# A change to a kernel

A Trainium2 kernel in raw Bass. Each change is traced through the code before it is run; then its result is given, and at the end why.

## The inputs

The reference program's inputs, by name, type and shape:

~~~text
L0_attn_x: float32 [8, 512, 128]
L0_attn_ln_g: float32 [128]
L0_attn_ln_b: float32 [128]
L0_attn_w_qkv: float32 [128, 384]
L0_attn_b_qkv: float32 [384]
L0_attn_w_rel: float32 [8, 16]
L0_attn_w_out: float32 [128, 128]
L0_attn_b_out: float32 [128]
L0_ffn_router_w: float32 [8, 128]
L0_ffn_W1: float32 [8, 128, 512]
L0_ffn_b1: float32 [8, 512]
L0_ffn_W2: float32 [8, 512, 128]
L0_ffn_b2: float32 [8, 128]
L1_attn_W_B: float32 [128, 128]
L1_attn_b_B: float32 [128]
L1_attn_W_C: float32 [128, 128]
L1_attn_b_C: float32 [128]
L1_attn_W_dt1: float32 [128, 32]
L1_attn_b_dt1: float32 [32]
L1_attn_W_dt2: float32 [32, 128]
L1_attn_b_dt2: float32 [128]
L1_attn_omega_base: float32 [128]
L1_attn_D: float32 [128]
L1_attn_W_out: float32 [128, 128]
L1_attn_b_out: float32 [128]
L1_ffn_gate_w: float32 [16, 128]
L1_ffn_w1: float32 [16, 128, 64]
L1_ffn_w2: float32 [16, 64, 128]
L1_ffn_w3: float32 [16, 128, 64]
L1_ffn_ws1: float32 [128, 128]
L1_ffn_ws2: float32 [128, 128]
L1_ffn_ws3: float32 [128, 128]
L2_attn_wq: float32 [128, 64]
L2_attn_bq: float32 [64]
L2_attn_wk: float32 [128, 64]
L2_attn_bk: float32 [64]
L2_attn_wv: float32 [128, 64]
L2_attn_bv: float32 [64]
L2_attn_wo: float32 [64, 128]
L2_attn_bo: float32 [128]
L2_ffn_Wg: float32 [128, 8]
L2_ffn_bg: float32 [8]
L2_ffn_W1: float32 [8, 128, 128]
L2_ffn_b1: float32 [8, 128]
L2_ffn_W2: float32 [8, 128, 128]
L2_ffn_b2: float32 [8, 128]
L3_attn_u: float32 [128, 16]
L3_attn_v: float32 [128, 16]
L3_attn_decay_logit: float32 [16]
L3_attn_alpha_logit: float32 [16]
L3_attn_k_base_gate_logit: float32 []
L3_attn_k_base_kernel: float32 [4]
L3_attn_proj_w: float32 [128, 128]
L3_attn_proj_b: float32 [128]
L3_attn_norm1_w: float32 [128]
L3_attn_norm2_w: float32 [128]
L3_attn_mlp_w1: float32 [128, 512]
L3_attn_mlp_b1: float32 [512]
L3_attn_mlp_w2: float32 [512, 128]
L3_attn_mlp_b2: float32 [128]
L3_ffn_wg: float32 [128, 8]
L3_ffn_W: float32 [8, 128, 128]
L3_ffn_b: float32 [8, 128]
~~~

## The kernel

This version passes the check below. Parts that the changes do not touch are left out, as marked.

~~~python
import numpy as np
import concourse.bass as bass
from concourse import mybir
from contextlib import ExitStack
FP = mybir.dt.float32
BF = mybir.dt.bfloat16
I32 = mybir.dt.int32
ACT = mybir.ActivationFunctionType
ALU = mybir.AluOpType
AX = mybir.AxisListType
B, S, D = 8, 512, 128
P = 128
# ... lines 13 to 15 left out
class Net:
    def __init__(self, nc, ctx):
# ... lines 18 to 22 left out
        self.ident = sb("ident", [P, P])
# ... lines 24 to 26 left out
class Scope:
# ... lines 28 to 30 left out
    def sb(self, name, shape, dt=FP):
        return self.ctx.enter_context(self.nc.sbuf_tensor(f"{self.tag}_{name}", shape, dt))
    def ps(self, name, shape=(P, 512), dt=FP):
        return self.ctx.enter_context(self.nc.psum_tensor(f"{self.tag}_{name}", list(shape), dt))
    def sem(self, name):
        handle = self.nc.alloc_semaphore(name=f"{self.tag}_{name}")
# ... lines 37 to 46 left out
def normalise_and_route(nc, net, tag, w, r, tables, kept, prefetch, fetched):
    with ExitStack() as ctx:
# ... lines 49 to 60 left out
        l_done, lT_done = p.sem("l_done"), p.sem("lT_done")
        g_done, lg_done = p.sem("g_done"), p.sem("lg_done")
        block = ctx.enter_context(nc.Block())
        n_loaded = 16
        def wait(eng, sem, n):
            if n > 0:
                eng.wait_ge(sem, n)
        def side_by_side(*stages):
            for c in range(-3, B):
                for f, k in stages:
                    if 0 <= c + k < B:
                        f(c + k)
        @block.sync
        def _(sp):
            sp.dma_start(wt[:, :], w).then_inc(loaded, 16)
            for dst, src in prefetch:
                sp.dma_start(dst, src).then_inc(fetched, 16)
            for c in range(B):
                sp.wait_ge(xn_done, c + 1)
                sp.dma_start(kept.rearrange("(t p) d -> p t d", p=P)[:, TC * c:TC * (c + 1), :],
                             xn[c][:, :, :]).then_inc(rows_kept, 16)
            sp.wait_ge(rows_kept, 16 * B)
        @block.gpsimd
        def _(pool):
            tables.fill(r, made)
        @block.vector
        def _(v):
            v.wait_ge(std_done, 1)
            nc.vector.reciprocal(net.rstd[:, :], std[:, :])
            v.drain()
            def norm(c):
                for k in range(TC):
                    t = TC * c + k
                    last = nc.vector.tensor_scalar(xn[c][:, k, :], net.x[:, t, :], net.stat[:, t, 0:1],
                                                   net.rstd[:, t:t + 1], ALU.subtract, ALU.mult)
                last.then_inc(xn_done, 1)
            def take_logits(c):
                v.wait_ge(g_done, c + 1)
                nc.vector.tensor_copy(lg[:, TC * c:TC * c + TC, :], gps[c % 2][:, :, :]).then_inc(lg_done, 1)
            side_by_side((norm, 3), (take_logits, 0))
            v.wait_ge(made, 1)
            v.drain()
            first_best(nc, v, r.lg, r.m, r.eq, r.idx, r.oh, r.iota, E)
            nc.vector.tensor_tensor(sh[:, :, :], r.lg[:, :, :], bcast(r.m[:, :], E), ALU.subtract).then_inc(shifted, 1)
            v.wait_ge(exped, 1)
            nc.vector.tensor_reduce(r.idx[:, :], sh[:, :, :], AX.X, ALU.add)
            v.drain()
            nc.vector.reciprocal(r.prob[:, :], r.idx[:, :])
        @block.tensor
        def _(pe):
            pe.wait_ge(loaded, n_loaded)
            def turn(c):
                pe.wait_ge(xn_done, c + 1)
                wait(pe, xT_done, c - 1)
                for k in range(TC):
                    last = nc.tensor.transpose(tps[c % 2][:, k * P:(k + 1) * P], xn[c][:, k, :], net.ident[:, :])
                last.then_inc(t_done, 1)
            def logits(c):
                pe.wait_ge(xT_done, c + 1)
                wait(pe, lT_done, c - 1)
                nc.tensor.matmul(lps[c % 2][0:E, :], wt[:, :], net.xT[:, c * S:(c + 1) * S],
                                 start=True, stop=True).then_inc(l_done, 1)
            def turn_logits(c):
                pe.wait_ge(lT_done, c + 1)
                wait(pe, lg_done, c - 1)
                for k in range(TC):
                    last = nc.tensor.transpose(gps[c % 2][:, k, :], lT[c % 2][:, k * P:(k + 1) * P], net.ident[0:E, 0:E])
                last.then_inc(g_done, 1)
            side_by_side((turn, 2), (logits, 1), (turn_logits, 0))
        @block.scalar
        def _(act):
            nc.scalar.activation(std[:, :], net.stat[:, :, 1], ACT.Sqrt, bias=net.epst[:, 0:1]).then_inc(std_done, 1)
            act.wait_ge(loaded, n_loaded)
            def copy_tokens(c):
                act.wait_ge(t_done, c + 1)
                nc.scalar.activation(net.xT[:, c * S:(c + 1) * S], tps[c % 2][:, :], ACT.Copy).then_inc(xT_done, 1)
            def copy_logits(c):
                act.wait_ge(l_done, c + 1)
                wait(act, g_done, c - 1)
                nc.scalar.activation(lT[c % 2][:, :], lps[c % 2][0:E, :], ACT.Copy).then_inc(lT_done, 1)
# ... lines 141 to 146 stand in the diff
    nc.vector.tensor_reduce(m[:, :], lg[:, :, :], AX.X, ALU.max)
    v.drain()
    nc.vector.tensor_tensor(eq[:, :, :], lg[:, :, :], bcast(m[:, :], E), ALU.is_equal)
    v.drain()
    nc.vector.scalar_tensor_tensor(eq[:, :, :], eq[:, :, :], float(-E), iota[:, :, :], ALU.mult, ALU.add)
    v.drain()
    nc.vector.tensor_reduce(idx[:, :], eq[:, :, :], AX.X, ALU.min)
    v.drain()
    return nc.vector.tensor_tensor(onehot[:, :, :], eq[:, :, :], bcast(idx[:, :], E), ALU.is_equal)
class Router:
    def __init__(self, nc, ctx, tag, E):
        p = Scope(nc, ctx, tag)
        self.E = E
        self.lg, self.eq, self.oh = p.sb("lg", [P, NT, E]), p.sb("eq", [P, NT, E]), p.sb("onehot", [P, NT, E])
        self.gate, self.iota = p.sb("gate", [P, NT, E]), p.sb("iota", [P, NT, E])
        self.m, self.idx, self.prob = p.sb("m", [P, NT]), p.sb("idx", [P, NT]), p.sb("prob", [P, NT])
def over_tiles(v, n):
    return v.unsqueeze(1).to_broadcast([v.shape[0], n, v.shape[1]])
class RouteTables:
    ROUNDS, K = 14, 4
    def __init__(self, nc, ctx, n_tiles):
        p = Scope(nc, ctx, "m0t")
        self.nc, self.n_tiles = nc, n_tiles
        self.tri, self.filled = p.sb("tri", [P, P]), p.sem("filled")
        self.step, self.tile, self.number = p.sb("step", [P, NT]), p.sb("tile", [P, n_tiles]), p.sb("number", [P, NT])
        self.slot, self.part = p.sb("slot", [P, P]), p.sb("part", [P, 1])
        self.digit, self.steps = p.sb("digit", [P, self.K]), p.sb("steps", [P, self.ROUNDS, self.K])
    def fill(self, r, made):
        pool, io = self.nc.gpsimd, dict(allow_small_or_imprecise_dtypes=True)
        pool.memset(self.tri[:, :], 1.0).then_inc(self.filled, 1)
        pool.iota(r.iota[:, :, :], pattern=[[0, NT], [1, r.E]], base=0, channel_multiplier=0, **io)
        pool.iota(self.step[:, :], pattern=[[P, NT]], base=0, channel_multiplier=0, **io)
        pool.iota(self.tile[:, :], pattern=[[1, self.n_tiles]], base=0, channel_multiplier=0, **io)
        pool.iota(self.slot[:, :], pattern=[[1, P]], base=0, channel_multiplier=0, **io)
        pool.iota(self.part[:, :], pattern=[[0, 1]], base=0, channel_multiplier=1, **io)
        pool.iota(self.number[:, :], pattern=[[1, NT]], base=0, channel_multiplier=0, **io)
        pool.iota(self.digit[:, :], pattern=[[1, self.K]], base=0, channel_multiplier=0, **io)
        for i in range(self.ROUNDS):
            pool.memset(self.steps[:, i, :], 0.5 / 4 ** i)
        pool.wait_ge(self.filled, 1)
        pool.affine_select(out=self.tri[:, :], in_=self.tri[:, :], compare_op=ALU.is_ge, fill=0.0,
                           base=-1, pattern=[[1, P]], channel_multiplier=-1).then_inc(made, 1)
def prefix_steps(nc, p, E, net, tri):
    tot, scan = p.sb("tot", [P, NT, E]), p.sb("scan", [P, NT, E])
    wps, tps = p.ps("wps", [P, NT, E]), p.ps("tps", [P, NT, E])
    mask_ready, counted = p.sem("mask_ready"), p.sem("counted")
    def on_tensor(pe, mask):
        pe.wait_ge(mask_ready, 1)
        flat = mask.rearrange("p t e -> p (t e)")
        nc.tensor.matmul(wps[:, :, :].rearrange("p t e -> p (t e)"), tri[:, :], flat, start=True, stop=True)
        nc.tensor.matmul(tps[:, :, :].rearrange("p t e -> p (t e)"), net.ones[:, :], flat,
                         start=True, stop=True).then_inc(counted, 1)
    def on_vector(v, loc, total=None):
        v.drain()
        v.sem_inc(mask_ready, 1)
        v.wait_ge(counted, 1)
        nc.vector.tensor_copy(tot[:, :, :], tps[:, :, :])
        v.drain()
        for e in range(E):
            nc.vector.tensor_tensor_scan(scan[:, :, e], net.ones[:, 0:NT], tot[:, :, e], 0.0, ALU.mult, ALU.add)
        v.drain()
        if total is not None:
            nc.vector.tensor_copy(total, scan[:, NT - 1, :])
            v.drain()
        nc.vector.tensor_tensor(scan[:, :, :], scan[:, :, :], tot[:, :, :], ALU.subtract)
        v.drain()
        nc.vector.tensor_tensor(loc, scan[:, :, :], wps[:, :, :], ALU.add)
        v.drain()
    return on_tensor, on_vector
def capacity_by_probability(nc, net, r, cap, tag, ahead, tables):
    E, TH = r.E, P // r.E
    rounds, K, digit = tables.ROUNDS, tables.K, tables.digit
    with ExitStack() as ctx:
        p = Scope(nc, ctx, tag + "_cap")
        key, cmp, loc = p.sb("key", [P, NT, E]), p.sb("cmp", [P, NT, E]), p.sb("loc", [P, NT, E])
        own, same = p.sb("own", [P, E]), p.sb("same", [P, TH, E])
        kT, gtT, eqT = p.sb("kT", [P, 2 * P]), p.sb("gtT", [P, 2 * P]), p.sb("eqT", [P, 2 * P])
        over = [p.sb(f"over{k}", [P, 2 * P]) for k in range(1, K)]
        jump, cand = p.sb("jump", [P, K]), p.sb("cand", [P, K])
        part, passed, t = p.sb("part", [P, K - 1]), p.sb("passed", [P, K - 1]), p.sb("t", [P, 1])
# ... lines 227 to 239 left out
        def _(sp):
# ... lines 241 to 244 left out
        def _(pe):
            pe.wait_ge(key_ready, 1)
            for h in range(2):
                last = nc.tensor.transpose(kps[:, h * P:(h + 1) * P], flat(key)[:, h * P:(h + 1) * P], net.ident[:, :])
# ... lines 249 to 255 left out
            for m, ps in ((gtT, gps), (eqT, eps)):
                for h in range(2):
                    last = nc.tensor.transpose(ps[:, h * P:(h + 1) * P], m[:, h * P:(h + 1) * P], net.ident[:, :])
# ... lines 259 to 261 left out
        def _(v):
# ... lines 263 to 265 left out
            nc.vector.tensor_reduce(own[:, :], net.ident[:, :].rearrange("p (t e) -> p e t", e=E), AX.X, ALU.add).then_inc(own_done, 1)
# ... lines 267 to 327 left out
def relative_attention(nc, net, d):
# ... lines 329 to 343 left out
    with ExitStack() as ctx:
# ... lines 345 to 410 left out
        before = mps_before()
# ... lines 412 to 442 left out
        def _(sp):
# ... lines 444 to 493 left out
        def _(pool):
# ... lines 495 to 524 left out
            nc.gpsimd.memset(net.ident[:, :], 0.0).then_inc(zeroed, 1)
            nc.gpsimd.memset(tiny[:, :], LN_EPS * LN_EPS).then_inc(zeroed, 1)
            pool.wait_ge(zeroed, 1)
            nc.gpsimd.affine_select(out=net.ident[:, :], in_=net.ident[:, :], compare_op=ALU.not_equal, fill=1.0,
# ... lines 529 to 561 left out
        def _(pe):
# ... lines 563 to 582 left out
            def turn_maxima(u):
                n = SLOTS * u + NS
                pe.wait_ge(a_used, NS * (u + 1))
                nc.tensor.transpose(aps[n % 3][0:NS, 0:P], nm[u % 2][:, :], net.ident[:, :]).then_inc(a_ready, 1)
# ... lines 587 to 602 left out
            def turn_outputs(u):
                pe.wait_ge(ot_copied, u + 1)
                claim("outputs", u)
                for q in range(TC):
                    last = nc.tensor.transpose(mps[:, q * P:(q + 1) * P], OT[u % 2][:, q * P:(q + 1) * P], net.ident[:, :])
                last.then_inc(ott_done, 1)
            def turn_sequence(b):
                pe.wait_ge(o_done, NG * (b + 1))
                claim("sequence", b)
                for q in range(TC):
                    last = nc.tensor.transpose(mps[:, q * P:(q + 1) * P], O[:, q, :], net.ident[:, :])
# ... lines 614 to 621 left out
            def turn_tokens(c, to):
                pe.wait_ge(xn_done, c + 1)
                for k in range(TC):
                    last = nc.tensor.transpose(to[:, k * P:(k + 1) * P], xn[c % 2][:, k, :], net.ident[:, :])
# ... lines 626 to 697 left out
        def _(act):
# ... lines 699 to 776 left out
        def _(v):
# ... lines 778 to 868 left out
def slots_by_expert(nc, net, gate, E, tables, expert_of, token, place):
# ... lines 870 to 872 left out
    with ExitStack() as ctx:
# ... lines 874 to 889 left out
        def _(pe):
# ... lines 891 to 899 left out
        def _(v):
# ... lines 901 to 949 left out
def tiles_by_expert(nc, net, N, expert_of, token, weights, F, fetched, n_fetched, xs, ys):
# ... lines 951 to 954 left out
    with ExitStack() as ctx:
# ... lines 956 to 959 left out
        xps, hps, yps = ([p.ps(f"{n}{i}") for i in range(2)] for n in ("xps", "hps", "yps"))
# ... lines 961 to 970 left out
        def _(sp):
# ... lines 972 to 977 left out
        def _(pool):
# ... lines 979 to 985 left out
        def _(pe):
            def turn(t):
                pe.wait_ge(x_loaded[t % NX], 16 * (t // NX + 1))
                wait(pe, xT_done, t - 1)
                nc.tensor.transpose(xps[t % 2][:, 0:P], x[t % NX][:, :], net.ident[:, :]).then_inc(x_turned, 1)
# ... lines 991 to 998 left out
            def down(t):
                wait(pe, y_done, t - 1)
                for f in range(nf):
                    pe.wait_ge(h_done, nf * t + f + 1)
                    last = nc.tensor.matmul(yps[t % 2][:, 0:D], hT[t % 2][:, f, :],
# ... lines 1004 to 1016 left out
        def _(act):
# ... lines 1018 to 1026 left out
        def _(v):
# ... lines 1028 to 1036 left out
            def output(t):
# ... lines 1038 to 1040 left out
                nc.vector.tensor_tensor(y[t % NB][:, :], yps[t % 2][:, 0:D], ws[t % 3][:, B2:B2 + D], ALU.add).then_inc(y_done, 1)
# ... lines 1042 to 1076 left out
class MemoryWeights:
    def __init__(self, nc, ctx, d):
# ... lines 1079 to 1081 left out
        E, _, I = f("w1").shape
# ... lines 1083 to 1101 left out
def memory_and_swiglu(nc, net, d, mw, place, ys):
# ... lines 1103 to 1105 left out
    E, _, I = f("w1").shape
    GROUPS, KEEP, TOP = 4, 2, 4
# ... lines 1108 to 1114 left out
    with ExitStack() as ctx:
# ... lines 1116 to 1138 left out
        yps, ops, bps, cps = p.ps("yps", [P, TC, D]), p.ps("ops"), p.ps("bps"), p.ps("cps")
# ... lines 1140 to 1145 left out
        W1_turned, W1T_done, W12_ready, W12_done = (p.sem(n) for n in ("W1_turned", "W1T_done", "W12_ready", "W12_done"))
# ... lines 1147 to 1157 left out
        here = lambda c: 0 <= c < B
# ... lines 1159 to 1164 left out
        def _(sp):
# ... lines 1166 to 1176 left out
        def _(pool):
# ... lines 1178 to 1206 left out
            nc.gpsimd.tensor_scalar(Dg[:, :], net.ident[:, :], Dc[:, :], None, ALU.mult).then_inc(diag, 1)
            fetch_back(0)
            for s in steps:
                for j in range(NW):
                    if here(s):
                        inner_units(s, j)
                if here(s + 6):
                    first_normal(s + 6)
                if 1 <= s + 9 < B:
                    fetch_back(s + 9)
        @block.tensor
        def _(pe):
            def up(c, j):
                u = NW * c + j
                if j == 0:
                    pe.wait_ge(xT2_done, min(c + 2, B))
                    pe.wait_ge(z_read, min(c + 5, B))
                    pe.wait_ge(shifted, min(c + 2, B))
                wait(pe, a_done, u - 1)
                nc.tensor.matmul(up_a[u % 2][:, :], w1[:, expert(j), :], net.xT[:, c * S:(c + 1) * S], start=True, stop=True)
                wait(pe, t_done, u - 1)
                nc.tensor.matmul(up_b[u % 2][:, :], w3[:, expert(j), :], net.xT[:, c * S:(c + 1) * S],
                                 start=True, stop=True).then_inc(up_done, 1)
            def down(c, k):
                if k == 0:
                    pe.wait_ge(h_done, NW * (c + 1))
                    wait(pe, y_added, c)
                for j in range(NW):
                    last = nc.tensor.matmul(yps[:, k, :], h[c % 2][:, j, k * P:(k + 1) * P], w2[:, expert(j), :],
                                            start=(j == 0), stop=(j == NW - 1))
                if k == TC - 1:
                    last.then_inc(y_done, 1)
            def outer(c):
                pe.wait_ge(r_done, c + 1)
                wait(pe, o_added, c)
                wait(pe, gT_done, c - 1)
                for q in range(TC):
                    tok = slice(q * P, (q + 1) * P)
                    nc.tensor.matmul(ops[:, tok], r[c % 2][:, tok], Wo[:, :], start=True, stop=False)
                    last = nc.tensor.matmul(ops[:, tok], net.xT[:, c * S + q * P:c * S + (q + 1) * P], Dg[:, :],
                                            start=False, stop=True)
                last.then_inc(o_done, 1)
            def turn_gates(c):
                pe.wait_ge(gate_done, c + 1)
                pe.wait_ge(o_added, min(c + 2, B))
                for k in range(TC):
                    last = nc.tensor.transpose(ops[0:E, k * P:(k + 1) * P], gate[:, TC * c + k, :], net.ident[:, :])
                last.then_inc(turned, 1)
            def turn_first(c):
                pe.wait_ge(xn1_done, c + 1)
                wait(pe, xT1_done, c)
                for k in range(TC):
                    last = nc.tensor.transpose(up_a[0][:, k * P:(k + 1) * P], xn1[c % 2][:, k, :], net.ident[:, :])
                last.then_inc(x1_turned, 1)
            def turn_second(c):
                pe.wait_ge(xn2_done, c + 1)
                wait(pe, xT2_done, c)
                for k in range(TC):
                    last = nc.tensor.transpose(up_a[1][:, k * P:(k + 1) * P], xn2[c % 2][:, k, :], net.ident[:, :])
                last.then_inc(x2_turned, 1)
            def steps_of_time(c):
                pe.wait_ge(xT1_done, c + 1)
                wait(pe, z_read, c)
                if c == 0:
                    pe.wait_ge(W12_done, 2)
                nc.tensor.matmul(up_b[0][:, :], W12[:, :], net.xT[:, c * S:(c + 1) * S], start=True, stop=True).then_inc(z_ready, 1)
            def join_tables():
                nc.tensor.transpose(yps[0:T1, 0, :], W1[:, :], net.ident[:, :]).then_inc(W1_turned, 1)
                pe.wait_ge(W1T_done, 1)
                nc.tensor.matmul(yps[:, 1, :], W1T[:, :], W2[:, :], start=True, stop=True)
                nc.tensor.matmul(yps[:, 2, 0:8], W2[:, :], b1[:, :].to_broadcast([T1, 8]), start=True, stop=True).then_inc(W12_ready, 1)
            def logits(c):
                pe.wait_ge(xT2_done, c + 1)
                wait(pe, shifted, c)
                for k in range(TC):
                    last = nc.tensor.matmul(up_b[1][:, k * E:(k + 1) * E], net.xT[:, c * S + k * P:c * S + (k + 1) * P],
                                            gw[:, :], start=True, stop=True)
                last.then_inc(lg_ready, 1)
            def input_gates(c):
                wait(pe, r_done, c)
                nc.tensor.matmul(bps[:, :], WB[:, :], net.xT[:, c * S:(c + 1) * S], start=True, stop=True)
# ... lines 1288 to 1293 stand in the diff
                        up(s, j)
                    if s >= 0 and here(s + 1) and j == MID:
# ... lines 1296 to 1301 stand in the diff
                    pe.wait_ge(t_done, NW * (s + 1))
                if s < 0 and here(s + 5):
                    steps_of_time(s + 5)
                if s >= 0 and here(s + 2):
                    turn_second(s + 2)
                if s >= 0 and here(s + 5):
                    steps_of_time(s + 5)
                if s >= 0 and here(s + 4):
                    input_gates(s + 4)
                if s >= 0 and here(s + 3):
                    outer(s + 3)
                if s < 0 and here(s + 2):
                    turn_second(s + 2)
                if here(s + 2):
                    logits(s + 2)
# ... lines 1317 to 1322 stand in the diff
                if here(s):
                    for k in range(TC):
                        down(s, k)
        @block.scalar
        def _(act):
            def silu(c, j):
                u = NW * c + j
                act.wait_ge(up_done, u + 1)
                wait(act, h_done, u - 2)
                nc.scalar.activation(sl[u % 3][:, :], up_a[u % 2][:, :], ACT.Silu).then_inc(a_done, 1)
            def keep_gates(c):
                act.wait_ge(turned, c + 1)
                wait(act, kept[c % 2], 16 * (c // 2))
                nc.scalar.activation(gT[c % 2][:, :], ops[0:E, :], ACT.Copy).then_inc(gT_done, 1)
            def second_normal(c):
                act.wait_ge(rstd2_done, c + 1)
                wait(act, x2_turned, c - 1)
                for k in range(TC):
                    tile = TC * c + k
                    last = nc.scalar.activation(xn2[c % 2][:, k, :], net.x[:, tile, :], ACT.Identity,
                                                scale=rstd2[:, tile:tile + 1], bias=moved[:, tile:tile + 1])
                last.then_inc(xn2_done, 1)
            def copy_first(c):
                act.wait_ge(x1_turned, c + 1)
                nc.scalar.activation(net.xT[:, c * S:(c + 1) * S], up_a[0][:, :], ACT.Copy).then_inc(xT1_done, 1)
            def copy_second(c):
                act.wait_ge(x2_turned, c + 1)
                nc.scalar.activation(net.xT[:, c * S:(c + 1) * S], up_a[1][:, :], ACT.Copy).then_inc(xT2_done, 1)
            def softplus_parts(c):
                act.wait_ge(z_ready, c + 1)
                wait(act, phi_done, c - 1)
                nc.scalar.activation(rz[c % 2][:, :], up_b[0][:, :], ACT.Relu, bias=b12[:, :])
                act.drain()
                nc.scalar.activation(az[:, :], up_b[0][:, :], ACT.Abs, bias=b12[:, :]).then_inc(z_read, 1)
            def softplus_exp(c):
                act.drain()
                nc.scalar.activation(az[:, :], az[:, :], ACT.Exp, scale=-1.0)
            def gate_exponentials(c):
                act.wait_ge(shifted, c + 1)
                nc.scalar.activation(scores[c % 2][:, :, :], scores[c % 2][:, :, :], ACT.Exp).then_inc(exped, 1)
            def softplus_log(c):
                act.drain()
                nc.scalar.activation(l[c % 2][:, :], az[:, :], ACT.Ln, bias=1.0).then_inc(sp_done, 1)
            def trig(c):
                act.wait_ge(phi_done, c + 1)
                wait(act, r_done, c - 1)
                nc.scalar.activation(sn[c % 2][:, :], ph[:, :], ACT.Sin)
                nc.scalar.activation(cn[c % 2][:, :], ph[:, :], ACT.Abs)
                act.drain()
                nc.scalar.activation(cn[c % 2][:, :], cn[c % 2][:, :], ACT.Sin, bias=half_pi[:, :], scale=-1.0).then_inc(trig_done, 1)
            def first_root(c):
                act.wait_ge(stat0_done, c + 1)
                tiles = slice(TC * c, TC * (c + 1))
                nc.scalar.activation(std[:, tiles], net.stat[:, tiles, 1], ACT.Sqrt, bias=net.epst[:, 0:1]).then_inc(std1_done, 1)
            def second_root(c):
                act.wait_ge(stat_done, c + 1)
                tiles = slice(TC * c, TC * (c + 1))
                nc.scalar.activation(std2[:, tiles], net.stat[:, tiles, 1], ACT.Sqrt, bias=net.epst[:, 0:1]).then_inc(std2_done, 1)
            act.wait_ge(consts, 1)
            act.wait_ge(W1_turned, 1)
            nc.scalar.activation(W1T[:, :], yps[0:T1, 0, :], ACT.Copy).then_inc(W1T_done, 1)
            act.wait_ge(W12_ready, 1)
            nc.scalar.activation(W12[:, :], yps[:, 1, :], ACT.Copy).then_inc(W12_done, 1)
            nc.scalar.activation(b12[:, :], yps[:, 2, 0:1], ACT.Identity, bias=b2[:, :]).then_inc(W12_done, 1)
            act.wait_ge(W12_done, 2)
            for s in steps:
                for j in range(NW):
                    if here(s):
                        silu(s, j)
                    if s >= 0 and here(s + 1) and j == MID:
                        keep_gates(s + 1)
                if here(s + 5):
                    copy_first(s + 5)
                if here(s + 2):
                    second_normal(s + 2)
                if here(s + 5):
                    softplus_parts(s + 5)
                if here(s + 2):
                    copy_second(s + 2)
                if here(s + 5):
# ... lines 1403 to 1418 left out
        def _(v):
# ... lines 1420 to 1504 left out
            def add_output(c):
                v.wait_ge(y_done, c + 1)
                xt = net.x[:, TC * c:TC * (c + 1), :]
                tt(xt, xt, yps[:, :, :], ALU.add).then_inc(y_added, 1)
# ... lines 1509 to 1578 left out
def causal_and_gelu(nc, net, d):
# ... lines 1580 to 1582 left out
    SPLACE = ((1, 0), (2, 0), (1, P), (0, 0))
    PROB = (0, P, 3 * P, 6 * P)
    TPLACE = ((0, 0), (1, 0), (2, 0), (1, 3 * P))
    ORDER = (1, 0, 2, 3)
    with ExitStack() as ctx:
# ... lines 1588 to 1606 left out
        tps, ups, yps = p.ps("tps"), p.ps("ups"), p.ps("yps", [P, TC, D])
# ... lines 1608 to 1628 left out
        def here(c):
            return 0 <= c < B
# ... lines 1631 to 1639 left out
        def _(sp):
# ... lines 1641 to 1677 left out
        def _(pool):
# ... lines 1679 to 1708 left out
        def _(pe):
            def turn_first(c):
                pe.wait_ge(xn1_done, c + 1)
                wait_for(pe, xT_done, c - 2)
                for k in range(TC):
                    last = nc.tensor.transpose(tps[:, tok(k)], xn1[c % 2][:, k, :], net.ident[:, :])
# ... lines 1715 to 1718 left out
            def join_tables():
                pe.wait_ge(v_loaded, 16)
                nc.tensor.transpose(ups[0:H, 0:P], wv[:, :], net.ident[:, :]).then_inc(wv_turned, 1)
# ... lines 1722 to 1731 left out
            def scores(c):
# ... lines 1733 to 1735 left out
                for q in ORDER:
                    bank, off = SPLACE[q]
                    n = (q + 1) * P
                    nc.tensor.matmul(sps[bank][:, off:off + n], qk[c % 2][0:H, q * P:n], kT[c % 2][:, 0:n],
                                     start=True, stop=True).then_inc(s_ready, 1)
            def turn_prob(c):
                pe.wait_ge(p_done, c + 1)
                for k in range(TC):
                    bank, off = TPLACE[k]
                    for q in range(k, TC):
                        last = nc.tensor.transpose(sps[bank][:, off + (q - k) * P:off + (q - k + 1) * P],
                                                   prob[c % 2][:, PROB[q] + k * P:PROB[q] + (k + 1) * P], net.ident[:, :])
# ... lines 1748 to 1757 left out
            def turn_second(c):
                pe.wait_ge(xn2_done, c + 1)
                wait_for(pe, qk_done, c + 1)
                for k in range(TC):
                    last = nc.tensor.transpose(tps[:, tok(k)], xn2[c % 2][:, k, :], net.ident[:, :])
# ... lines 1763 to 1769 left out
            def turn_choice(c):
                pe.wait_ge(oh_done, c + 1)
                for k in range(TC):
                    last = nc.tensor.transpose(ups[0:E, tok(k)], oh[c % 2][:, k, :], net.ident[:, :])
# ... lines 1774 to 1781 left out
            def down(c, k):
# ... lines 1783 to 1787 left out
                nc.tensor.matmul(yps[:, k, :], ohT[c % 2][:, tok(k)], b2[:, :], start=True, stop=False)
                for e in range(E):
                    last = nc.tensor.matmul(yps[:, k, :], h[c % 2][:, e, tok(k)], W2[:, e, :], start=False, stop=(e == E - 1))
# ... lines 1791 to 1849 left out
        def _(act):
# ... lines 1851 to 1880 left out
            def exponentials(c):
# ... lines 1882 to 1884 left out
                for q in ORDER:
                    bank, off = SPLACE[q]
                    n = (q + 1) * P
                    last = nc.scalar.activation(prob[c % 2][:, PROB[q]:PROB[q] + n], sps[bank][:, off:off + n], ACT.Exp,
# ... lines 1889 to 1926 left out
        def _(v):
# ... lines 1928 to 1935 left out
            def maxima(c):
                wait_for(v, p_done, c - 2)
                for i, q in enumerate(ORDER):
                    bank, off = SPLACE[q]
                    v.wait_ge(s_ready, TC * c + (1, 3, 3, 4)[i])
                    dg = sps[bank][:, off + q * P:off + (q + 1) * P]
                    tt(dg, dg, mask[:, :], ALU.add)
                v.drain()
                for q in ORDER:
                    bank, off = SPLACE[q]
                    last = nc.vector.tensor_reduce(nb[c % 2][:, q:q + 1], sps[bank][:, off:off + (q + 1) * P], AX.X, ALU.max,
                                                   negate=True)
                last.then_inc(nb_done, 1)
            def copy_prob(c):
                v.wait_ge(p_turned, c + 1)
                wait_for(v, o_ready, c - 2)
                for k in range(TC):
                    bank, off = TPLACE[k]
                    last = nc.vector.tensor_copy(PT[k][c % 2][:, :], sps[bank][:, off:off + (TC - k) * P])
# ... lines 1955 to 1994 left out
            def add_output(c):
                v.wait_ge(y_done, c + 1)
                xt = net.x[:, tiles(c), :]
                tt(xt, xt, yps[:, :, :], ALU.add).then_inc(y_added, 1)
# ... lines 1999 to 2052 left out
def decay_mlp_and_linear(nc, net, d, out):
# ... lines 2054 to 2062 left out
    GROUPS = ((0, (B - 2) * TC), ((B - 2) * TC, NT))
    assert QR <= ST
    with ExitStack() as ctx:
# ... lines 2066 to 2094 left out
        small, aps, yps = p.ps("small"), p.ps("aps"), p.ps("yps", [P, TC, D])
# ... lines 2096 to 2125 left out
        def here(c):
            return 0 <= c < B
# ... lines 2128 to 2135 left out
        def _(sp):
# ... lines 2137 to 2161 left out
        def _(pool):
# ... lines 2163 to 2234 left out
        def _(pe):
            def turn_first(c):
                pe.wait_ge(hn_done, c + 1)
                wait_for(pe, xT_done, c - 4)
                for k in range(TC):
                    last = nc.tensor.transpose(tps[:, tok(k)], hn[c % 3][:, k, :], net.ident[:, :])
                last.then_inc(h_turned, 1)
            def project_wide(c):
# ... lines 2243 to 2245 left out
                for k in range(TC):
                    bank = aps if k < 2 else qps
                    last = nc.tensor.matmul(bank[:, W * (k % 2):W * (k % 2 + 1)], hT[c % 2][:, tok(k)], wide[:, :],
# ... lines 2249 to 2251 left out
            def turn_factors(c):
# ... lines 2253 to 2255 left out
                for k in range(TC):
                    nc.tensor.transpose(qps[0:QR + R, tok(k)], Q5[c % 2][:, k, :, :].rearrange("p b r -> p (b r)"),
                                        net.ident[:, :])
                wait_for(pe, h2_done, c - 1)
                for k in range(TC):
                    last = nc.tensor.transpose(kps[0:QR, tok(k)], K5[c % 2][:, k, 0:NB, :].rearrange("p b r -> p (b r)"),
                                               net.ident[:, :])
# ... lines 2263 to 2287 left out
            def turn_second(c):
                pe.wait_ge(xn2_done, c + 1)
                wait_for(pe, QT_done, c + 1)
                for k in range(TC):
                    last = nc.tensor.transpose(qps[:, tok(k)], xn2[c % 2][:, k, :], net.ident[:, :])
# ... lines 2293 to 2300 left out
            def down(c, k):
# ... lines 2302 to 2304 left out
                for f in range(NF):
                    last = nc.tensor.matmul(yps[:, k, :], hb[c % 2][:, f, tok(k)], w2[:, f, :],
# ... lines 2307 to 2309 left out
            def turn_third(c):
                pe.wait_ge(xn3_done, c + 1)
                wait_for(pe, hT_done, c + 3)
                for k in range(TC):
                    last = nc.tensor.transpose(tps[:, tok(k)], xn3[c % 2][:, k, :], net.ident[:, :])
                last.then_inc(x3_turned, 1)
            def logits(c):
                pe.wait_ge(xT_done, c + 1)
                wait_for(pe, SS_done, c + 2)
                bank = small if c < B - 1 else tps
                for k in range(TC):
                    last = nc.tensor.matmul(bank[:, E * k:E * (k + 1)], net.xT[:, c * S + k * P:c * S + (k + 1) * P], wr[:, :],
                                            start=True, stop=True)
                last.then_inc(lg_done, 1)
            def count(g):
                pe.wait_ge(oh_done, g + 1)
                bank, n = (aps, tps)[g], (GROUPS[g][1] - GROUPS[g][0]) * E
                chosen = oh[:, GROUPS[g][0]:GROUPS[g][1], :].rearrange("p t e -> p (t e)")
                nc.tensor.matmul(bank[:, 0:n], tri[:, :], chosen, start=True, stop=True)
                nc.tensor.matmul(bank[:, n:2 * n], net.ones[:, :], chosen, start=True, stop=True).then_inc(counted_in, 1)
            def turn_gates(c):
# ... lines 2331 to 2337 left out
                nc.tensor.transpose((yps[:, 0, :] if c else tps)[0:TC * E, 0:P], gates[:, tiles(c), :].rearrange("p a b -> p (a b)"),
                                    net.ident[:, :]).then_inc(gates_turned, 1)
            def add_bias(c):
                pe.wait_ge(gT_done, c + 1)
                nc.tensor.matmul(yps[:, :, :].rearrange("p a b -> p (a b)") if c else tps[:, :], gT[c % 2][:, :],
                                 bd[:, :, :].rearrange("p a b -> p (a b)"), start=True, stop=True).then_inc(bias_ready, 1)
            def products(t):
# ... lines 2345 to 2353 left out
                for q, bank, done in ((1, high_bank, high_ready), (0, low_bank, low_ready)):
                    if t >= 3:
                        pe.wait_ge((low_added, scaled)[q], t - 2)
                    nc.tensor.matmul(bank[t % 3][:, :], net.xT[:, t * P:(t + 1) * P],
# ... lines 2358 to 2415 left out
        def _(act):
# ... lines 2417 to 2445 left out
            def copy_wide(c):
# ... lines 2447 to 2449 left out
                for q, bank in enumerate((aps, qps)):
                    act.wait_ge(hq_ready, 2 * c + q + 1)
                    nc.scalar.activation(hq[c % 2][:, 2 * q:2 * q + 2, :].rearrange("p a b -> p (a b)"), bank[:, 0:2 * W],
# ... lines 2453 to 2468 left out
            def keep_gates(c):
# ... lines 2470 to 2472 left out
                nc.scalar.activation(gT[c % 2][:, :], (yps[:, 0, :] if c else tps)[0:TC * E, 0:P], ACT.Copy).then_inc(gT_done, 1)
# ... lines 2474 to 2536 left out
        def _(v):
# ... lines 2538 to 2601 left out
            def add_output(c):
# ... lines 2603 to 2605 left out
                tt(xt, xt, yps[:, :, :], ALU.add).then_inc(x_added, 1)
# ... lines 2607 to 2641 left out
            def locate(g):
                a, b = GROUPS[g]
                part, bank, n = slice(a, b), (aps, tps)[g], (b - a) * E
                v.wait_ge(counted_in, g + 1)
                nc.vector.tensor_copy(flat(tot[:, part, :]), bank[:, n:2 * n])
# ... lines 2647 to 2654 left out
                tt(flat(loc[:, part, :]), flat(loc[:, part, :]), bank[:, 0:n], ALU.add).then_inc(scanned, 1)
# ... lines 2656 to 2667 left out
            def add_linear_bias(c):
                v.wait_ge(bias_ready, c + 1)
                xt = flat(net.x[:, tiles(c), :])
                tt(xt, xt, flat(yps[:, :, :]) if c else tps[:, :], ALU.add).then_inc(bias_added, 1)
# ... lines 2672 to 2696 left out
            ts(G0[:, :], net.ident[:, :], ker[:, 0:1], None, ALU.mult)
            ts(G1[:, :], net.ident[:, 0:K - 1], 0.0, None, ALU.mult)
            for t in range(1, K):
                v.drain()
                stt(G0[:, t:P], net.ident[:, 0:P - t], ker[:, t:t + 1], G0[:, t:P], ALU.mult, ALU.add)
                stt(G1[:, 0:t], net.ident[:, P - t:P], ker[:, t:t + 1], G1[:, 0:t], ALU.mult, ALU.add)
# ... lines 2703 to 2756 left out
        net = Net(nc, ctx)
# ... lines 2758 to 2820 left out
~~~

## The check

Each version is built for the chip and then run in the instruction-level simulator with its race detector on. The run must end, and the outputs must be finite and agree with the reference within bounds. A version can fail by a data race, a semaphore race, a deadlock, NaN or inf, wrong values, a read of memory that it has not written, or a refusal by the build. The simulator fills memory that was never written with NaN and refuses most reads of bytes that still belong to an earlier tile.

## Change 1, to the kernel above

~~~diff
--- before.py
+++ after.py
@@ -141,6 +141,9 @@
             side_by_side((copy_tokens, 2), (copy_logits, 1))
             act.wait_ge(shifted, 1)
             nc.scalar.activation(sh[:, :, :], sh[:, :, :], ACT.Exp).then_inc(exped, 1)
+def keep_busy(nc, net, bank, n):
+    for _ in range(n):
+        nc.tensor.matmul(bank, net.ident[:, :], net.ident[:, :], start=True, stop=True)
 def bcast(ap, n):
     return ap.unsqueeze(len(ap.shape)).to_broadcast(list(ap.shape) + [n])
 def first_best(nc, v, lg, m, eq, idx, onehot, iota, E):
@@ -1288,6 +1291,7 @@
                 nc.tensor.matmul(cps[:, :], WC[:, :], net.xT[:, c * S:(c + 1) * S], start=True, stop=True).then_inc(bc_ready, 1)
             join_tables()
             pe.wait_ge(diag, 1)
+            keep_busy(nc, net, yps[:, 3, :], 50)
             for s in steps:
                 for j in range(NW):
                     if here(s):
@@ -1296,6 +1300,8 @@
                         turn_gates(s + 1)
                 if here(s):
                     pe.wait_ge(a_done, NW * (s + 1))
+                if s < 0 and here(s + 5):
+                    keep_busy(nc, net, yps[:, 3, :], 10)
                 if here(s + 5):
                     turn_first(s + 5)
                 if here(s):
@@ -1317,6 +1323,7 @@
                 if s < 0 and here(s + 1):
                     turn_gates(s + 1)
                 if s < 0 and here(s + 4):
+                    keep_busy(nc, net, yps[:, 3, :], 8)
                     input_gates(s + 4)
                 if s < 0 and here(s + 3):
                     outer(s + 3)
~~~

### Trace

1. Hunks in order.
   - Hunk 1 adds `keep_busy(nc, net, bank, n)`: n matmuls of `net.ident` by `net.ident` into `bank`, `start=True, stop=True`, with no semaphore.
   - Hunk 2 issues 50 of them into `yps[:, 3, :]` after `pe.wait_ge(diag, 1)`.
   - Hunk 3 issues 10 before `turn_first(s + 5)` for s < 0.
   - Hunk 4 issues 8 before `input_gates(s + 4)` for s < 0.
   - Every new write goes to the PSUM tensor `yps` of `memory_and_swiglu`. No semaphore count changes.

2. Operand legality. `yps` is `p.ps("yps", [P, TC, D])`, fp32, with TC = S/P = 4 tiles (as `tok` slices of 128 over S = 512 imply). That is 4·128·4 = 2048 bytes per partition, exactly one bank. `yps[:, 3, :]` is columns 384 to 511, 128 wide, on all four quadrants. Both inputs are [128, 128] fp32 in SBUF. The output fits one bank, so the instruction is legal.

3. Are the bytes of `net.ident` written? `join_tables` already transposes with `net.ident[:, :]` earlier on the same queue, and an earlier phase builds it by memset and affine_select. The new reads come after a read of those same bytes. No unwritten read arises from it.

4. Do the start flags destroy a live partial sum? By the Trainium skill's PSUM page, a first matmul clears written bits over the whole 2 KiB bank, not data. In `join_tables` both matmuls are single with `stop=True`, and their data in rows 1 and 2 stays. `down` accumulates over j for one k, but it runs only for `here(s)`, s >= 0, while the hunk 3 and 4 calls require s < 0. At s = -1 the fillers precede `down(0, 0)` in PE order, and that begins with `start=(j == 0)`. The values of rows 0 to 2 survive.

5. Who else touches the `yps` bank near hunk 2? PE order in `join_tables`: transpose to `yps[0:T1, 0, :]` (W1_turned = 1), `pe.wait_ge(W1T_done, 1)`, matmul to `yps[:, 1, :]`, matmul to `yps[:, 2, 0:8]` (W12_ready = 1). ACT then passes `act.wait_ge(W12_ready, 1)` and reads `yps[:, 1, :]` into `W12`, then `yps[:, 2, 0:1]` into `b12`. Only those two reads raise `W12_done`, to 1 and then 2.

6. Does PE wait for those reads before the 50 fillers? The only wait between is `pe.wait_ge(diag, 1)`. `diag` is raised by the GpSimd instruction `nc.gpsimd.tensor_scalar(Dg[:, :], net.ident[:, :], Dc[:, :], ...)`, whose operands are unrelated to `yps` and `W12`. The lines ahead of it in the pool block are left out; none printed makes it depend on `W12_done`. If diag is already 1, filler 1 is issued immediately behind the matmul that raises W12_ready, just when ACT starts its 128-column read.

7. Is it saved by disjoint columns? The fillers write columns 384 to 511; ACT reads 128 to 255 and then 256. The Trainium skill's PSUM page states that two engines in the same bank and 32-partition quadrant collide even at different addresses, and that the chip does not arbitrate: it raises an error and colliding reads mostly return wrong data. Both sides cover the same bank, and their quadrants overlap. Disjoint columns do not close this.

8. Does the existing wait cover it? PE's `pe.wait_ge(W12_done, 2)` stands inside `steps_of_time` under `c == 0`. That call is at s = -5, after the 50 fillers and also after the 10 of hunk 3 in that iteration. In the old code the next PE access to `yps` was `down(0, 0)` at s = 0, well behind that wait. The fillers move a `yps` write ahead of it. Nothing printed orders the 50 against the two ACT reads.

9. The remaining sites. Hunk 4 at s = -4 is after `steps_of_time(0)` on PE, so W12_done = 2 already holds; the same goes for hunk 3 from s = -4 to -1. `add_output` reads `yps` only after `y_done`, first raised in `down(0, 3)` at s = 0, after every filler. Those sites close. Hunk 3 at s = -5 shares the fault of step 8.

10. Could it hang? The fillers wait on nothing and signal nothing, and no wait was moved, so no cycle appears.

11. Ranking: the unordered PE write against the ACT reads of the `yps` bank at hunk 2 comes first, on the first pass through the phase; hunk 3 at s = -5 repeats it. The forecast is a data race in the form of a PSUM bank conflict. The remaining doubt is an ordering through the unprinted pool lines ahead of `diag`.

Verdict before the run: it fails with a data race (chance of passing: 13 in 100).

### Result

The version failed with a data race.

~~~text
PsumBankConflict: PSUM bank conflict (core 0): Activation READ(p1_yps) and the earlier PE WRITE(p1_yps) both use PSUM bank 4, partitions 0-31, and nothing orders them: the earlier instruction is PE instruction #2342 and engine Activation is only synchronized with PE instructions through #2333.
Prior Instruction I-10975 :  PE Matmult out=[dt.float32@p1_yps_set+384:[[512, 128], [1, 128]]] in=[dt.float32@ident_set:[[128, 128], [1, 128]], dt.float32@ident_set:[[128, 128], [1, 128]]] start_tensor_calc=True stop_tensor_calc=True tile_size=(128, 128) tile_position=(0, 0) 
Current Instruction I-12053 : ACT Activation wait:S[p1_W12_ready]>=1 out=[dt.float32@p1_W12_set:[[128, 128], [1, 128]]] in=[dt.float32@p1_yps_set+128:[[512, 128], [1, 128]], 0, 1, 0] func=ActivationFunctionType.Copy  update:S[p1_W12_done]++1
~~~

## Trying a fix

Steps 5 to 8 found it: PE #2342 is a filler writing `p1_yps` at offset 384, ACT's current read starts at offset 128 to fill `W12`, and ACT is synchronized with PE only through #2333. PE must wait for `W12_done` at 2 before the 50 fillers; that also covers hunk 3.

~~~diff
--- before.py
+++ after.py
@@ -1292,4 +1292,5 @@
             join_tables()
             pe.wait_ge(diag, 1)
+            pe.wait_ge(W12_done, 2)
             keep_busy(nc, net, yps[:, 3, :], 50)
             for s in steps:
~~~

Both ACT reads of `yps` raise `W12_done`, so count 2 puts them before every filler. ACT's printed waits up to there need `consts`, `W1_turned` and `W12_ready`, and PE has issued its two raisers already, so no cycle shows; the later wait in `steps_of_time` becomes redundant and harmless. No count or space total changes. The remaining risk is a left-out access to the same bank or a left-out dependence of `consts`. Chance of passing: 93 in 100.

The patched version passed the check.

The run confirms the one added wait in the simulator; the patched version was not run on a chip. It cures the fault and keeps all three filler sites, but gives up the overlap of the 50 fillers with ACT's reads of `yps` for `W12` and `b12`. "Both ACT reads of `yps`" undercounts: a third fills `W1T`, and `W1T_done` already orders it. That hunk 3 was exposed rests on reading; no run tested it alone.

## Why change 1 failed

The Trainium skill's PSUM page guards by bank and quadrant, so an unused column range is no protection.

A chip would be exposed too (not run): colliding reads mostly return wrong data, which would enter `W12` or `b12`.

The trace in hindsight. The forecast was right, and steps 5 to 8 decided it. Step 6 rested on left-out pool lines ahead of `diag`; the message settles that doubt, since it finds nothing ordering the pair. The message names the first ACT read; the second, for `b12`, was exposed as well by the same reasoning. The exposure of the 10 fillers at s = -5 is gone in the patched version, because the new wait precedes the loop on the same PE queue.

To carry over. When filler matmuls are added into an unused part of a PSUM bank, check that every access by another engine to that bank and quadrant, read or write and in whatever columns, is ordered before the fillers or after them. A wait that stands later on the PE queue does not protect the filler.
